# A change to a kernel

A Trainium2 kernel in raw Bass. Each change is traced through the code before it is run; then its result is given, and at the end why.

## The inputs

From the reference program:

~~~python
kernel_name = 'mk_metaformer_d1_conv_nhwc256_r4_9af472'
~~~

The reference program's inputs, by name, type and shape:

~~~text
x: float32 [2, 32, 32, 64]
L0_conv_W_prep: float32 [64, 1280]
L0_conv_b_prep: float32 [1280]
L0_conv_intrinsic: float32 [8, 15, 15, 65]
L0_conv_W_fin: float32 [256, 64]
L0_conv_b_fin: float32 [64]
L0_ffn_Wr: float32 [64, 8]
L0_ffn_br: float32 [8]
L0_ffn_ln_g: float32 [8, 64]
L0_ffn_ln_b: float32 [8, 64]
L0_ffn_W1: float32 [8, 64, 256]
L0_ffn_b1: float32 [8, 256]
L0_ffn_W2: float32 [8, 256, 64]
L0_ffn_b2: float32 [8, 64]
~~~

## The kernel

This version passes the check below. Parts that the changes do not touch are left out, as marked.

~~~python
from contextlib import ExitStack
import concourse.bass as bass
from concourse import mybir
F32 = mybir.dt.float32
F32R = mybir.dt.float32r
I32 = mybir.dt.int32
BF16 = mybir.dt.bfloat16
ALU = mybir.AluOpType
ACT = mybir.ActivationFunctionType
AX = mybir.AxisListType
P = 128
C = 64
NH, HD = 8, 32
WH = 8
WT = WH * WH
NW = 32
NPAIR = NW // 2
NG = NPAIR // 4
TOK = NW * WT
SIDE = 2 * WH - 1
NREL = SIDE * SIDE
NE, HID = 8, 256
EPS_C, EPS_T, EPS_S = 1e-6, 1e-5, 1e-5
QN, Q, K_, KM, V = range(5)
LAG = 16
KINDS = [QN, QN, KM, KM, Q, Q]
def key_tile(i):
    s, g = divmod(i, 2)
    return g, s
def stage_b():
    order = []
    for c in range(4):
        for tile, numbers in ((True, range(2)), (False, range(4)), (True, range(2, 8))):
            order += [(tile, c, i) for i in numbers]
    return order
def make_plan():
    plan = [(("b1",), 3, 1)] + [(("xt", j), (0, 1, 2, 7)[j], 1) for j in range(NG)]
    def prep(c, n):
        return [(("bd", c, n), 4 + n, 1)]
# ... lines 40 to 49 left out
    for step in range(LAG + NG * 4 + 2):
        plan += [(u, b, r) for u, b, r in pe_steps(step)]
    return plan
def pe_steps(t):
    s = []
    if t < NPAIR:
        if t == 0:
            s.append((("v", 0), 6, 1))
        s.append((("score", t), t % 2, 1))
        if t + 1 < NPAIR:
            s.append((("v", t + 1), 6, 1))
    if 1 <= t <= NPAIR:
        s.append((("o", t - 1), 2 + (t - 1) % 2, 1))
    if 2 <= t <= NPAIR + 1 and (t - 2) % 4 == 3:
        s.append((("ss", (t - 2) // 4), 4, 1))
    def late(lag, *uses):
        j, r = divmod(t - lag, 4)
        return [((use[0], j) + use[1:], bank, 1) for use, bank in uses] if r == 0 and 0 <= j < NG else []
    if t < LAG:
        s += late(6, (("st",), 5)) + late(10, (("on", 0), 7), (("on", 1), 5))
    s += late(15, (("lg",), 6)) + late(11, (("y",), 7))
    u = t - LAG
    if 0 <= u < 4 * NG:
        s += [(("h", 4 * u), (4 * u) % 3, 1), (("h", 4 * u + 1), (4 * u + 1) % 3, 1)]
    if t >= LAG:
        s += late(6, (("st",), 5)) + late(10, (("on", 0), 7))
    s += late(17, (("gt",), 6))
    if 1 <= u <= 4 * NG:
        s.append((("e", u - 1), 3 + (u - 1) % 2, 1))
    if t >= LAG:
        s += late(10, (("on", 1), 5))
    s += late(14, (("x2",), 6))
    if 0 <= u < 4 * NG:
        s += [(("h", 4 * u + 2), (4 * u + 2) % 3, 1), (("h", 4 * u + 3), (4 * u + 3) % 3, 1)]
    if 1 <= u <= 4 * NG:
        s.append((("gb", u - 1), 5, 1))
    if 0 <= u < 4 * NG:
        s.append((("e part", u), 3 + u % 2, 0))
    return s + late(LAG + 5, (("out",), 6))
def metaformer_kernel(nc, x, W_prep, b_prep, rel, rel0, W_fin, b_fin, Wr, br, ln_g, ln_b, W1, b1,
                      W2, b2, out):
    before, at_fill, at_drain = {}, {}, {}
# ... lines 92 to 99 left out
        before[use] = (bank, open_part.pop(bank, drains[bank]))
# ... lines 101 to 103 left out
    with ExitStack() as ctx:
        sem = lambda name: ctx.enter_context(nc.semaphore(name))
        bank_filled = [sem(f"bank{b}_filled") for b in range(8)]
        bank_drained = [sem(f"bank{b}_drained") for b in range(8)]
        PS = [ctx.enter_context(nc.psum_tensor(f"PS{b}", [P, 512], F32)) for b in range(8)]
        def filled(*use):
            return bank_filled[at_fill[use][0]], at_fill[use][1]
        def drained(*use):
            return bank_drained[at_drain[use][0]], at_drain[use][1]
        base = 16640
        arena = ctx.enter_context(nc.sbuf_tensor("arena", [P, (229344 - base - 512) // 4], F32))
        cursor = [base]
        def sb(name, shape, dt=F32, at=None):
            size = 2 if dt == BF16 else 4
            for n in shape[1:]:
                size *= n
            size = -(-size // 32) * 32
            where = at if at is not None else cursor
            t = nc.alloc_sbuf_tensor_at(name, shape, dt, offset=where[0])
            where[0] += size
            return t
        XR = sb("XR", [P, NPAIR, C])
        W2s = sb("W2s", [P, 16, C])
        KT = sb("KT", [P, 2, TOK])
        XC = sb("XC", [P, TOK], F32R)
        WVH = sb("WVH", [P, 256], F32R)
        WVL = sb("WVL", [P, 256], F32R)
        WF = sb("WF", [P, 2, C])
        IDN = sb("IDN", [P, P])
        IDB = sb("IDB", [P, P], BF16)
        ONES2 = sb("ONES2", [P, 32])
        SEL = sb("SEL", [24, 4, P], BF16)
        TRI = sb("TRI", [P, NE, NE], BF16)
        BP = sb("BP", [P, 10])
        B1 = sb("B1", [P, 16])
        B1P = sb("B1P", [P, 16])
        B2 = sb("B2", [P, 4])
        LNG = sb("LNG", [P, NE])
        BRB = sb("BRB", [P, NE])
        WRs = sb("WRs", [P, NE])
        WRR = sb("WRR", [P, 2, NE], F32R)
        MV = sb("MV", [P, NPAIR, 2])
        RZ = sb("RZ", [P, 3, NG, 4])
        NHALF = sb("NHALF", [P, 32])
        BNS = sb("BNS", [P, 4, 6])
        tn_at = [cursor[0]]
        TN = sb("TN", [P, NPAIR, 4, 2, WT])
        tm_at = [cursor[0]]
        TM = sb("TM", [P, P, WT])
        bd_at = [[cursor[0]], [cursor[0] + 32768]]
        BD = [sb(f"BD{n}", [P, 2, 4, 1024]) for n in range(2)]
        region = cursor[0]
        XN = sb("XN", [P, NPAIR, 2, C], at=tm_at)
        CEN = sb("CEN", [P, P], at=tm_at)
        LNB = sb("LNB", [C, NE], at=tm_at)
        BFB = sb("BFB", [P, C], at=tm_at)
        RB = sb("RB", [NH, NREL], at=tm_at)
        EB = sb("EB", [NH, WH, SIDE, WH], at=tm_at)
        VE = sb("VE", [P, NPAIR], at=tm_at)
        RS = sb("RS", [P, NPAIR], at=tm_at)
        RA = sb("RA", [P, NPAIR], at=tm_at)
        BNX = sb("BNX", [P, NPAIR, 6], at=tm_at)
        WARM = sb("WARM", [P, 1], at=tm_at)
        NB = sb("NB", [P, NPAIR], at=tm_at)
        WS = sb("WS", [P, 1280], at=tm_at)
        REL = sb("REL", [P, 2, 2, NREL], at=tm_at)
        PN = sb("PN", [P, 2, WH, SIDE, WH], at=tm_at)
        W1E = sb("W1E", [C, NE * HID], at=[tn_at[0]])
        SQ = sb("SQ", [P, NPAIR, 512], at=[tn_at[0]])
        r_at = [region]
        WHI = sb("WHI", [P, 1024], F32R, at=r_at)
        WLO = sb("WLO", [P, 1024], F32R, at=r_at)
        XS = sb("XS", [P, NW, WT], F32R, at=r_at)
        ab_at = [r_at[0]]
        PM = sb("PM", [P, 2, WH, SIDE, WH], at=r_at)
        BI = sb("BI", [P, 4, WT], at=r_at)
        stg1 = r_at[0] + 4 * 2048
        STG = [sb(f"STG{n}", [P, 2, 1024], at=r_at) for n in range(2)]
        late = [region]
        OR = sb("OR", [P, 8, 4, 2, HD + 1], at=late)
        ON = sb("ON", [P, 4, 2, 4, HD], at=late)
        ONT = sb("ONT", [P, 4, 2, P], at=late)
        VA = sb("VA", [P, 4, 4, 2], at=late)
        VB = sb("VB", [P, 4, 4, 2], at=late)
        RSC = sb("RSC", [P, 4, 4, 2], at=late)
        PX = sb("PX", [P, 4, NE], at=late)
        M1 = sb("M1", [P, 4], at=late)
        AR = sb("AR", [P, 4, NE], at=late)
        G3 = sb("G3", [P, 4, 3, NE], BF16, at=late)
        ab_at[0] = max(ab_at[0], late[0])
        SR = [sb(f"SR{n}", [P, 512], at=ab_at) for n in range(2)]
        ab_at[0] += 4096
        BV = [sb(f"BV{n}", [P, NH, 2, HD + 1], at=ab_at) for n in range(3)]
# ... lines 197 to 199 left out
        SSB = sb("SSB", [P, 512], at=rest)
        LG = sb("LG", [P, 4, NE], at=rest)
        PR = sb("PR", [P, 4, NE], at=rest)
        Z = sb("Z", [P, 4, C], at=rest)
        Z2 = sb("Z2", [P, 4, 2, C], at=rest)
        CG = sb("CG", [P, 4, NE, NE], at=rest)
        CE = sb("CE", [P, 4, NE, NE], BF16, at=rest)
# ... lines 207 to 211 left out
        GT = sb("GT", [24, TOK], BF16, at=bd_at[0])
        HR = [sb(f"HR{n}", [P, 512], at=bd_at[1]) for n in range(4)]
        GB = [sb(f"GB{n}", [P, 512], at=bd_at[1]) for n in range(2)]
        AC = [sb(f"AC{n}", [P, 512], at=bd_at[1]) for n in range(2)]
        GM = sb("GM", [P, 512], at=bd_at[1])
        scratch = nc.dram_tensor("bias_rows", [NH, WH, SIDE * WH], F32).ap()
# ... lines 218 to 232 left out
        consts_ready = sem("consts_ready")
# ... lines 234 to 260 left out
        g3_ready = sem("g3_ready")
        w1h_ready = sem("w1h_ready")
        w1l_ready = sem("w1l_ready")
        down_done = sem("down_done")
        gate_done = sem("gate_done")
        xb_ready = sem("xb_ready")
        def moved(c):
            return bd_in[c % 2], 4 * 16 * (c // 2 + 1)
        N_SMALL = 9
        ZERO = [BD[n][:, :, :, :].rearrange("p g h o -> p (g h o)") for n in range(2)]
        ZEROS = (7, 5)
        block = ctx.enter_context(nc.Block())
        @block.sync
        def _(sp):
            for j in range(NG):
                sp.dma_start(XR[:, 4 * j:4 * j + 4, :], x[:, 4 * j:4 * j + 4, :]).then_inc(x_in[j], 16)
            sp.dma_start(WS[0:C, :], W_prep).then_inc(wprep_in, 16)
            sp.dma_start(WS[C:P, :], W_prep).then_inc(wprep_in, 16)
            sp.dma_start(BP[:, :], b_prep).then_inc(bp_in, 16)
            sp.dma_start(W1E[:, :].rearrange("p (e h) -> p e h", e=NE), W1).then_inc(w1e_in, 16)
            sp.dma_start(REL[:, 0, :, :], rel[:, 0, :, :]).then_inc(reln_in, 16)
            sp.dma_start(REL[:, 1, :, :], rel[:, 1, :, :]).then_inc(relm_in, 16)
            sp.dma_start(B1[:, :], b1).then_inc(b1_in, 16)
            for dst, src in ((B2[:, :], b2), (LNG[0:C, :], ln_g), (LNG[C:P, :], ln_g),
                             (BFB[:, :], b_fin.partition_broadcast(P)),
                             (BRB[:, :], br.partition_broadcast(P)), (WRs[0:C, :], Wr), (WRs[C:P, :], Wr),
                             (WF[:, :, :], W_fin), (W2s[:, :, :], W2)):
                sp.dma_start(dst, src).then_inc(small_in, 16)
            for c in range(6):
                for n in range(4):
                    sp.wait_ge(*drained("bd", c, n))
                if c < 2:
                    sp.wait_ge(bd_zeroed[c], ZEROS[c])
                else:
                    sp.wait_ge(*filled("t", 8 * (c - 2) + 7))
                for h in range(4):
                    r = slice(HD * h, HD * h + HD)
                    sp.dma_start(BD[c % 2][r, :, h, :], STG[c % 2][r, :, :]).then_inc(bd_in[c % 2], 16)
                if c == 1:
                    sp.wait_ge(bias_rows, 1)
                    sp.dma_start(scratch, EB[:, :, :, :].rearrange("h j r c -> h j (r c)")).then_inc(bias_out, 16)
                    sp.wait_ge(bias_out, 16)
                    for g in range(2):
                        for oy in range(WH):
                            lo = (WH - 1 - oy) * WH
                            src = scratch[4 * g:4 * g + 4, :, lo:lo + WT].rearrange("h j i -> j h i")
                            r0 = g * C + oy * WH
                            sp.dma_start(BI[r0:r0 + WH, :, :], src).then_inc(bias_in, 16)
            sp.wait_ge(*filled("score", NPAIR // 2 - 1))
            for half in range(2):
                if half:
                    sp.wait_ge(w1l_ready, 4)
                for d in range(2):
                    sp.dma_start(W1R[d * C:d * C + C, :, :], W1[:, 4 * half:4 * half + 4, :]).then_inc(w1r_in, 16)
            for j in range(NG):
                sp.wait_ge(*drained("out", j))
                sp.dma_start(out[:, 4 * j:4 * j + 4, :], XR[:, 4 * j:4 * j + 4, :]).then_inc(result_out, 16)
            sp.wait_ge(result_out, 16 * NG)
        NDVE = 3
        @block.gpsimd
        def _(pool):
            n = [0]
            def step(ins):
                n[0] += 1
                ins.then_inc(pool_step, 1)
                pool.wait_ge(pool_step, n[0])
# ... lines 327 to 342 left out
            step(pool.memset(CEN[C:P, C:P], -1.0 / WT))
            pool.wait_ge(consts_ready, 1)
            pool.tensor_tensor(CEN[:, :], CEN[:, :], IDN[:, :], ALU.add).then_inc(consts_ready, 1)
            pool.wait_ge(relm_in, 16)
            for ij in range(WH):
                src = REL[:, 1, :, :].rearrange("p g (r c) -> p g r c", c=SIDE)
                pool.tensor_copy(PM[:, :, ij, :, :], src[:, :, :, WH - 1 - ij:2 * WH - 1 - ij]).then_inc(pm_ready, 1)
            pool.wait_ge(small_in, 16 * N_SMALL)
            pool.wait_ge(xn_ready, NDVE)
            pool.wait_ge(xn2_ready, NG - NDVE)
            nc.gpsimd.tensor_tensor(XR[:, :, :], XR[:, :, :], BFB[:, :].unsqueeze(1).to_broadcast([P, NPAIR, C]),
                                    ALU.add).then_inc(xb_ready, 1)
            pool.wait_ge(xb_ready, 1)
            step(pool.memset(ONES2[:, :], 0.0))
            step(pool.memset(ONES2[0:C, 0:1], 1.0))
            step(pool.memset(ONES2[C:P, 1:2], 1.0))
            step(pool.memset(SEL[:, :, :], 0.0))
            sel = SEL[:, :, :].rearrange("k p (d c) -> k p d c", d=2)
            for part in range(3):
                step(pool.affine_select(out=sel, in_=sel, compare_op=ALU.not_equal, fill=1.0, base=-NE * part,
                                        pattern=[[-2, 4], [-1, 2], [0, C]], channel_multiplier=1))
            step(pool.memset(TRI[:, :, :], 1.0))
            step(pool.affine_select(out=TRI[:, :, :], in_=TRI[:, :, :], compare_op=ALU.is_gt, fill=0.0, base=0,
                                    pattern=[[1, NE], [-1, NE]], channel_multiplier=0))
            pool.tensor_copy(IDB[:, :], IDN[:, :]).then_inc(consts_ready, 1)
# ... lines 368 to 374 left out
            G = nc.gpsimd
            for t in range(NPAIR + 12):
                j, r = divmod(t - 6, 4)
                if r == 0 and 0 <= j < NG:
                    pool.wait_ge(*drained("st", j))
                    vb = VB[:, :, :, :].rearrange("p q h g -> p (q h g)")
                    step(G.tensor_scalar(vb, vb, 0.0, 1.0 / (WT - 1), ALU.max, ALU.mult))
# ... lines 382 to 386 left out
                j, r = divmod(t - 12, 4)
                if r == 0 and 0 <= j < NG:
# ... lines 389 to 399 left out
                    pool.wait_ge(rz_ready, 3 * j + 2)
                    G.tensor_tensor(work, work, r2, ALU.mult).then_inc(rz_ready, 1)
                    pool.wait_ge(rz_ready, 3 * j + 3)
        @block.tensor
        def _(pe):
            def begin(*use):
                bank, count = before[use]
                if count:
                    pe.wait_ge(bank_drained[bank], count)
                return PS[bank]
            def end(ins, *use):
                ins.then_inc(bank_filled[at_fill[use][0]], 1)
            def shift_bias(experts):
                for e in experts:
                    for c in range(2):
                        m = nc.tensor.matmul(PS[3][:, 2 * e + c:2 * e + c + 1],
                                             W1E[:, e * HID + c * P:e * HID + c * P + P],
                                             LNB[:, e:e + 1], start=True, stop=True)
                return m
# ... lines 419 to 429 left out
            def centred(j):
                if j == 0:
                    pe.wait_ge(consts_ready, 2)
                ps = begin("xc", j)
                for n in range(4):
                    m = nc.tensor.matmul(ps[:, n * P:n * P + P],
                                         XN[:, 4 * j + n, :, :].rearrange("p d c -> p (d c)"), CEN[:, :],
                                         start=True, stop=True)
                end(m, "xc", j)
            def keys(g, s):
                ps = begin("k", g, s)
                end(project(ps, K_, g, XS[:, 8 * s:8 * s + 8, :]), "k", g, s)
            def project(ps, kind, g, moving):
                col = kind * 256 + g * P
                nc.tensor.matmul(ps[:, :], WHI[:, col:col + P], moving, start=True, stop=False)
                return nc.tensor.matmul(ps[:, :], WLO[:, col:col + P], moving, start=False, stop=True)
            def prep(c, n):
                g, s = divmod(n, 2)
                half = c % 2
                if KINDS[c] == Q:
                    w0 = 16 * half + 8 * s
                    moving = XS[:, w0:w0 + 8, :]
                else:
                    moving = XS[:, 16 * s:16 * s + 16, 32 * half:32 * half + 32]
                ps = begin("bd", c, n)
                end(project(ps, KINDS[c], g, moving), "bd", c, n)
# ... lines 456 to 498 left out
            def values(t):
                ps = begin("v", t)
                nc.tensor.matmul(ps[:, 0:256], XC[:, t * P:t * P + P], WVH[:, :], start=True, stop=False)
                end(nc.tensor.matmul(ps[:, 0:256], XC[:, t * P:t * P + P], WVL[:, :], start=False, stop=True), "v", t)
# ... lines 503 to 525 left out
            def weighted(t):
                pe.wait_ge(*drained("score", t))
                pe.wait_ge(*drained("v", t))
                ps = begin("o", t)
                for h in range(4):
                    for g in range(2):
                        dst = ps[g * C:g * C + C, h * 66:h * 66 + 66]
                        m = nc.tensor.matmul(dst, SR[t % 3][:, (2 * h + g) * C:(2 * h + g) * C + C],
                                             BV[t % 3][:, 4 * g + h, :, :].rearrange("p w d -> p (w d)"),
                                             start=True, stop=True)
                end(m, "o", t)
            def squares(j):
                pe.wait_ge(sq_ready, 4 * j + 4)
                ps = begin("ss", j)
                for q in range(4):
                    m = nc.tensor.matmul(ps[32 * q:32 * q + 32, :], ONES2[:, :], SQ[:, 4 * j + q, :],
                                         start=True, stop=True)
                end(m, "ss", j)
            def hidden(n):
                u, r = divmod(n, 4)
                j, ep = divmod(u, 4)
                c, d = divmod(r, 2)
                col = (2 * ep + d) * HID + c * P
                ps = begin("h", n)
                nc.tensor.matmul(ps[:, :], W1H[:, col:col + P], X2[:, j * 512:j * 512 + 512], start=True, stop=False)
                end(nc.tensor.matmul(ps[:, :], W1L[:, col:col + P], X2[:, j * 512:j * 512 + 512],
                                     start=False, stop=True), "h", n)
            def down(u, c):
                ep = u % 4
                pe.wait_ge(*drained("h", 4 * u + 2 * c))
                pe.wait_ge(*drained("h", 4 * u + 2 * c + 1))
                ps = begin("e part", u) if c == 0 else PS[before[("e", u)][0]]
                for d in range(2):
                    m = nc.tensor.matmul(ps[d * C:d * C + C, :], W2s[:, 2 * (2 * ep + d) + c, :],
                                         HR[(2 * c + d) % 4][:, :], start=(c == 0), stop=(c == 1),
                                         skip_group_check=True)
                m.then_inc(down_done if c == 0 else bank_filled[before[("e", u)][0]], 1)
            for t in range(LAG + 4 * NG + 2):
                for use, _, _ in pe_steps(t):
                    kind, a = use[0], use[1]
                    if kind == "v":
                        if a == 0:
                            pe.wait_ge(wvh_ready, 1)
                            pe.wait_ge(wvl_ready, 1)
                            pe.wait_ge(*drained("xc", NG - 1))
                        values(a)
                    elif kind == "score":
# ... lines 573 to 607 left out
                    elif kind == "lg":
                        if a == 0:
                            pe.wait_ge(wrr_ready, 1)
                        pe.wait_ge(*drained("x2", a))
                        ps = begin("lg", a)
                        for q in range(4):
# ... lines 614 to 624 left out
                    elif kind == "gt":
                        pe.wait_ge(g3_ready, a + 1)
                        ps = begin("gt", a)
                        half_words = ps[0:24, 0:256].bitcast(BF16)
                        for q in range(4):
                            m = nc.tensor.transpose(half_words[:, q * P:q * P + P],
                                                    G3[:, q, :, :].rearrange("p k e -> p (k e)"), IDB[:, :])
                        end(m, "gt", a)
                    elif kind == "gb":
                        if a % 4 == 0:
                            pe.wait_ge(*drained("gt", a // 4))
                        ps = begin("gb", a)
                        end(nc.tensor.matmul(ps[:, :], SEL[:, a % 4, :], GT[:, (a // 4) * 512:(a // 4) * 512 + 512],
                                             start=True, stop=True), "gb", a)
                    elif kind == "h":
# ... lines 640 to 642 left out
                        if a % 16 == 0:
                            pe.wait_ge(*drained("x2", a // 16))
                        hidden(a)
                    elif kind == "e part":
                        down(a, 0)
                    elif kind == "e":
                        down(a, 1)
                    elif kind == "out":
                        last = a == NG - 1
                        pe.wait_ge(gate_done, 3 * a + (2 if last else 3))
                        ps = begin("out", a)
                        for src in [AC[a % 2], GM] if last else [AC[a % 2]]:
                            if src is GM:
                                pe.wait_ge(*drained("e", 4 * NG - 1))
                            for q in range(4):
                                m = nc.tensor.matmul(ps[:, q * P:q * P + P], src[:, q * P:q * P + P], IDN[:, :],
# ... lines 659 to 662 left out
        def weight_steps(t):
            return {9: (0, 1), 10: (2, 3), 13: (4, 5), 14: (6, 7)}.get(t, ())
        def twice(x):
            return x.unsqueeze(1).to_broadcast([P, 2, C])
        def token_order(c, dst):
            return dst if KINDS[c] == Q else dst.rearrange("p (o w) -> p o w", w=NW)
        def stage(engine, add, c, n):
            g, s = divmod(n, 2)
            if c >= 2:
                engine.wait_ge(*moved(c - 2))
            engine.wait_ge(*filled("bd", c, n))
            bias = BP[:, 2 * KINDS[c] + g:2 * KINDS[c] + g + 1]
            if KINDS[c] == Q:
                last = add(STG[c % 2][:, g, 512 * s:512 * s + 512], PS[4 + n][:, :], bias)
            else:
                last = add(token_order(c, STG[c % 2][:, g, :])[:, :, 16 * s:16 * s + 16],
                           PS[4 + n][:, :].rearrange("p (w o) -> p o w", w=16), bias)
            last.then_inc(bank_drained[4 + n], 1)
        def move_tn(engine, copy, tile, g):
            o0 = 4 * tile
            engine.wait_ge(*filled("t", tile))
            for w in range(2):
                src = PS[tile % 4][g * C:g * C + C, :].rearrange("p (o h t w) -> p w h t o", o=4, h=4, w=2)[:, w]
                last = copy(TN[w * C:w * C + C, :, :, g, o0:o0 + 4].rearrange("p t h o -> p h t o"), src)
            last.then_inc(bank_drained[tile % 4], 1)
        @block.scalar
        def _(act):
            A = nc.scalar.activation
            def act_spread(dst, src, bias):
                return A(dst, src, ACT.Identity, bias=bias)
# ... lines 693 to 726 left out
            for j in range(NG):
                act.wait_ge(*filled("xc", j))
                A(XC[:, 512 * j:512 * j + 512], PS[4 + j][:, :], ACT.Copy).then_inc(xchi_ready, 1)
            act.wait_ge(small_in, 16 * N_SMALL)
            A(WVH[:, :], WS[:, V * 256:], ACT.Copy).then_inc(wvh_ready, 1)
            A(WRR[:, 0, :], WRs[:, :], ACT.Copy).then_inc(wrh_ready, 1)
            for tile, c, i in stage_b():
                if not tile:
# ... lines 735 to 737 left out
            def hidden_act(n):
                u, r = divmod(n, 4)
                ep = u % 4
                c, d = divmod(r, 2)
                col = 2 * (2 * ep + d) + c
                act.wait_ge(*filled("h", n))
                if n >= 4:
                    u0, c0 = divmod(n // 2 - 2, 2)
                    if c0:
                        act.wait_ge(*filled("e", u0))
                    else:
                        act.wait_ge(down_done, u0 + 1)
                b = n % 3
                A(HR[n % 4][:, :], PS[b][:, :], ACT.Gelu, bias=B1P[:, col:col + 1]).then_inc(bank_drained[b], 1)
            def high_half(t):
                j, r = divmod(t - 14, 4)
                if r == 0 and 0 <= j < NG:
                    act.wait_ge(*filled("x2", j))
                    A(X2[:, 512 * j:512 * j + 512], PS[6][:, :], ACT.Copy).then_inc(x2hi_ready, 1)
            def output_transposed(t):
                j, r = divmod(t - 10, 4)
                if r == 0 and 0 <= j < NG:
                    for half in range(2):
                        act.wait_ge(*filled("on", j, half))
                        if half == 0 and j >= 1:
                            act.wait_ge(*filled("y", j - 1))
                        for q in range(2):
                            src = PS[7 - 2 * half][:, 2 * q * P:2 * q * P + 2 * P]\
                                .rearrange("p (w g o) -> p g w o", w=2, g=2)
                            last = A(ONT[:, 2 * half + q, :, :].rearrange("p g (w o) -> p g w o", w=2), src, ACT.Copy)
                        last.then_inc(bank_drained[7 - 2 * half], 1)
            def spread_weights(t):
                j, r = divmod(t - 17, 4)
                if r == 0 and 0 <= j < NG:
                    act.wait_ge(*filled("gt", j))
                    A(GT[:, 512 * j:512 * j + 512], PS[6][0:24, 0:256].bitcast(BF16),
                      ACT.Copy).then_inc(bank_drained[6], 1)
            def router_tanh(t):
                j, r = divmod(t - 16, 4)
                if r == 0 and 0 <= j < NG:
                    act.wait_ge(arg_ready, j + 1)
                    A(PX[:, :, :], AR[:, :, :], ACT.Tanh).then_inc(tanh_ready, 1)
            for t in range(LAG + 4 * NG + 1):
                if t < NPAIR:
# ... lines 782 to 806 left out
                if 5 <= t and (t - 5) % 4 == 0 and (t - 5) // 4 < NG:
# ... lines 808 to 812 left out
                    act.wait_ge(*filled("ss", j))
                    A(SSB[:, :], PS[4][:, :], ACT.Copy).then_inc(bank_drained[4], 1)
                if t < LAG:
                    output_transposed(t)
# ... lines 817 to 824 left out
                if 0 <= u < 4 * NG:
                    if u == 0:
                        act.wait_ge(*filled("score", NPAIR - 1))
                        act.wait_ge(*drained("b1"))
                for n in range(4 * u, 4 * u + 4):
                    if n == 4 * u + 2:
                        if t >= LAG:
                            output_transposed(t)
                            high_half(t)
                        spread_weights(t)
                        router_tanh(t)
                    if 0 <= u < 4 * NG:
                        hidden_act(n)
                if 1 <= u <= 4 * NG:
                    if u >= 3:
                        act.wait_ge(*drained("e", u - 3))
                    act.wait_ge(*filled("gb", u - 1))
                    A(GB[(u - 1) % 2][:, :], PS[5][:, :], ACT.Copy).then_inc(bank_drained[5], 1)
        @block.vector
        def _(dve):
            n = [0]
            def step(ins):
                n[0] += 1
                ins.then_inc(dve_step, 1)
                dve.wait_ge(dve_step, n[0])
            V_ = nc.vector
            def inverse_root(y, v, work):
                step(V_.tensor_scalar(y.bitcast(I32), v.bitcast(I32), -0.5, float(0x5F3759DF), ALU.mult, ALU.add))
                for _ in range(3):
                    step(V_.scalar_tensor_tensor(out=work, in0=y, scalar=-0.5, in1=y, op0=ALU.mult, op1=ALU.mult))
                    step(V_.tensor_tensor(work, work, v, ALU.mult))
                    step(V_.scalar_tensor_tensor(out=y, in0=work, scalar=1.5, in1=y, op0=ALU.add, op1=ALU.mult))
            def moments(xin, j):
                for q in range(4):
                    last = V_.bn_stats(BNS[:, q, :], xin[:, q, :])
                step(last)
                for q in range(4):
                    last = V_.bn_aggr(MV[:, 4 * j + q, :], BNS[:, q, :])
                return last
            def normalise(dst, xin, root, j):
                for q in range(4):
                    last = V_.tensor_scalar(dst(q), xin(q), MV[:, 4 * j + q, 0:1], root(q), ALU.subtract, ALU.mult)
                return last
# ... lines 868 to 892 left out
            def dve_spread(dst, src, bias):
                return V_.tensor_scalar(dst, src, bias, None, ALU.add)
# ... lines 895 to 921 left out
            for is_tile, c, i in stage_b():
# ... lines 923 to 927 left out
                else:
# ... lines 929 to 936 left out
                    V_.tensor_tensor(TM[:, :, i0:i0 + 4].rearrange("p (h w) i -> p h w i", h=4),
                                     PS[tile % 4][:, :].rearrange("p (i h w) -> p h w i", i=4, h=4),
                                     bias.to_broadcast([P, 4, NW, 4]), ALU.add)\
                        .then_inc(bank_drained[tile % 4], 1)
            dve.wait_ge(*drained("t", 15))
            def score_variance(t):
                j, r = divmod(t - 6, 4)
                if r == 0 and 0 <= j < NG:
                    q0 = (4 * j) % 8
                    dve.wait_ge(*drained("o", 4 * j + 3))
                    sums = OR[:, q0:q0 + 4, :, :, HD].rearrange("p q h w -> p q (h w)")
                    step(V_.scalar_tensor_tensor(out=VA[:, :, :, :].rearrange("p q h w -> p q (h w)"), in0=sums,
                                                 scalar=-1.0 / WT, in1=sums, op0=ALU.mult, op1=ALU.mult))
                    if j >= 1:
                        dve.wait_ge(rsc_ready, j)
                    dve.wait_ge(*filled("st", j))
                    ss = PS[5][:, :].rearrange("p (h q r) -> p q h r", h=4, q=4)[:, :, :, 0:2]
                    V_.tensor_tensor(VB[:, :, :, :], ss, VA[:, :, :, :], ALU.add).then_inc(bank_drained[5], 1)
            for t in range(LAG + 4 * NG + 3):
                u = t - LAG - 2
                if 0 <= u < 4 * NG:
                    j, ep = divmod(u, 4)
                    if ep == 0 and j >= 2:
                        dve.wait_ge(*filled("out", j - 2))
                    dve.wait_ge(*drained("gb", u))
                    dve.wait_ge(*filled("e", u))
                    if u >= 2:
                        dve.wait_ge(gate_done, u - 1 - (u - 1) // 4)
                    b = 3 + u % 2
                    dst = AC[j % 2] if ep == 0 else GM
                    ins = V_.scalar_tensor_tensor(out=dst[:, :], in0=PS[b][:, :], scalar=B2[:, ep:ep + 1],
                                                  in1=GB[u % 2][:, :], op0=ALU.add, op1=ALU.mult)
                    ins.then_inc(bank_drained[b], 1)
                    if ep and u < 4 * NG - 1:
                        dve.wait_ge(*drained("e", u))
                        V_.tensor_tensor(AC[j % 2][:, :], AC[j % 2][:, :], GM[:, :], ALU.add).then_inc(gate_done, 1)
                j, r = divmod(t - LAG - 6, 4)
                if r == 0 and 0 <= j < NG:
# ... lines 975 to 977 left out
                    step(V_.tensor_tensor(y, parts[:, :, 0, :], y, ALU.add))
                    V_.tensor_tensor(y, parts[:, :, 1, :], y, ALU.add).then_inc(bank_drained[6], 1)
                if t < NPAIR:
                    if t == 0:
# ... lines 982 to 1000 left out
                if r == 0 and 0 <= j < NG:
                    q0 = (4 * j) % 8
                    dve.wait_ge(rsc_ready, j + 1)
                    if j >= 1:
                        dve.wait_ge(*filled("on", j - 1, 0))
                        dve.wait_ge(*filled("on", j - 1, 1))
                    for q in range(4):
                        V_.tensor_tensor(ON[:, q, :, :, :].rearrange("p w h d -> p h w d"),
                                         OR[:, q0 + q, :, :, 0:HD],
                                         RSC[:, q, :, :].unsqueeze(3).to_broadcast([P, 4, 2, HD]),
                                         ALU.mult).then_inc(on_ready, 1)
                j, r = divmod(t - 16, 4)
                if r == 0 and 0 <= j < NG:
                    dve.wait_ge(tanh_ready, j + 1)
                    step(V_.scalar_tensor_tensor(out=PR[:, :, :], in0=PX[:, :, :], scalar=1.0, in1=PR[:, :, :],
                                                 op0=ALU.add, op1=ALU.mult))
                    if j >= 1:
                        dve.wait_ge(*filled("gt", j - 1))
                    step(V_.tensor_copy(G3[:, :, 0, :], PR[:, :, :]))
                    step(V_.tensor_tensor(PR[:, :, :], PR[:, :, :], G3[:, :, 0, :], ALU.subtract))
                    step(V_.tensor_copy(G3[:, :, 1, :], PR[:, :, :]))
                    V_.tensor_tensor(G3[:, :, 2, :], PR[:, :, :], G3[:, :, 1, :], ALU.subtract).then_inc(g3_ready, 1)
                j, r = divmod(t - 12, 4)
                if r == 0 and 0 <= j < NG:
                    x1 = XR[:, 4 * j:4 * j + 4, :]
                    dve.wait_ge(*filled("y", j))
                    V_.tensor_tensor(x1, PS[7][:, 0:256].rearrange("p (q c) -> p q c", q=4), x1,
                                     ALU.add).then_inc(bank_drained[7], 1)
                    dve.wait_ge(*drained("y", j))
                    moments(x1, j).then_inc(mv_ready, 1)
                j, r = divmod(t - 13, 4)
                if r == 0 and 0 <= j < NG:
# ... lines 1033 to 1036 left out
                    if j >= 1:
                        dve.wait_ge(*filled("x2", j - 1))
                    V_.tensor_tensor(Z2[:, :, :, :], Z[:, :, :].unsqueeze(2).to_broadcast([P, 4, 2, C]),
                                     RZ[:, 1, j, :].unsqueeze(2).unsqueeze(3).to_broadcast([P, 4, 2, C]),
                                     ALU.mult).then_inc(z2_ready, 1)
                j, r = divmod(t - 14, 4)
                if r == 0 and 0 <= j < NG:
# ... lines 1044 to 1078 left out
def kernel(**inputs):
# ... lines 1080 to 1103 left out
    args = [nc.dram_tensor(f"in_{k}", v.shape, mybir.dt.from_np(v.dtype), kind="ExternalInput").ap()
            for k, v in arrays.items()]
    out = nc.dram_tensor("out", (P, NPAIR, C), F32, kind="ExternalOutput").ap()
# ... lines 1107 to 1111 left out
~~~

## The check

Each version is built for the chip and then run in the instruction-level simulator with its race detector on. The run must end, and the outputs must be finite and agree with the reference within bounds. A version can fail by a data race, a semaphore race, a deadlock, NaN or inf, wrong values, a read of memory that it has not written, or a refusal by the build. The simulator fills memory that was never written with NaN and refuses most reads of bytes that still belong to an earlier tile.

## Change 1, to the kernel above

~~~diff
--- before.py
+++ after.py
@@ -65,27 +65,17 @@
     def late(lag, *uses):
         j, r = divmod(t - lag, 4)
         return [((use[0], j) + use[1:], bank, 1) for use, bank in uses] if r == 0 and 0 <= j < NG else []
-    if t < LAG:
-        s += late(6, (("st",), 5)) + late(10, (("on", 0), 7), (("on", 1), 5))
-    s += late(15, (("lg",), 6)) + late(11, (("y",), 7))
     u = t - LAG
-    if 0 <= u < 4 * NG:
-        s += [(("h", 4 * u), (4 * u) % 3, 1), (("h", 4 * u + 1), (4 * u + 1) % 3, 1)]
-    if t >= LAG:
-        s += late(6, (("st",), 5)) + late(10, (("on", 0), 7))
-    s += late(17, (("gt",), 6))
-    if 1 <= u <= 4 * NG:
-        s.append((("e", u - 1), 3 + (u - 1) % 2, 1))
-    if t >= LAG:
-        s += late(10, (("on", 1), 5))
-    s += late(14, (("x2",), 6))
-    if 0 <= u < 4 * NG:
-        s += [(("h", 4 * u + 2), (4 * u + 2) % 3, 1), (("h", 4 * u + 3), (4 * u + 3) % 3, 1)]
-    if 1 <= u <= 4 * NG:
-        s.append((("gb", u - 1), 5, 1))
-    if 0 <= u < 4 * NG:
-        s.append((("e part", u), 3 + u % 2, 0))
-    return s + late(LAG + 5, (("out",), 6))
+    if u < 0:
+        return s + late(6, (("st",), 5)) + late(10, (("on", 0), 7), (("on", 1), 5)) + late(15, (("lg",), 6)) \
+            + late(11, (("y",), 7)) + late(14, (("x2",), 6))
+    if u < 4 * NG:
+        s += [(("h", 4 * u + k), k, 1) for k in range(4)]
+    s += late(10, (("on", 0), 7), (("on", 1), 6)) + late(15, (("lg",), 6))
+    product = [(("e", u - 1), 5 - (u - 1) % 2, 1)] if 1 <= u <= 4 * NG else []
+    gates = [(("gb", u - 1), 7, 1)] if 1 <= u <= 4 * NG else []
+    s += product + gates if u < 4 * NG else gates + product
+    return s + late(11, (("y",), 6)) + late(6, (("st",), 6)) + late(14, (("x2",), 6)) + late(LAG + 5, (("out",), 6))
 def metaformer_kernel(nc, x, W_prep, b_prep, rel, rel0, W_fin, b_fin, Wr, br, ln_g, ln_b, W1, b1,
                       W2, b2, out):
     before, at_fill, at_drain = {}, {}, {}
@@ -130,9 +120,7 @@
         WVL = sb("WVL", [P, 256], F32R)
         WF = sb("WF", [P, 2, C])
         IDN = sb("IDN", [P, P])
-        IDB = sb("IDB", [P, P], BF16)
         ONES2 = sb("ONES2", [P, 32])
-        SEL = sb("SEL", [24, 4, P], BF16)
         TRI = sb("TRI", [P, NE, NE], BF16)
         BP = sb("BP", [P, 10])
         B1 = sb("B1", [P, 16])
@@ -165,6 +153,7 @@
         BNX = sb("BNX", [P, NPAIR, 6], at=tm_at)
         WARM = sb("WARM", [P, 1], at=tm_at)
         NB = sb("NB", [P, NPAIR], at=tm_at)
+        PW = sb("PW", [P, 4, 4, 2, C], at=[tm_at[0]])
         WS = sb("WS", [P, 1280], at=tm_at)
         REL = sb("REL", [P, 2, 2, NREL], at=tm_at)
         PN = sb("PN", [P, 2, WH, SIDE, WH], at=tm_at)
@@ -189,7 +178,7 @@
         PX = sb("PX", [P, 4, NE], at=late)
         M1 = sb("M1", [P, 4], at=late)
         AR = sb("AR", [P, 4, NE], at=late)
-        G3 = sb("G3", [P, 4, 3, NE], BF16, at=late)
+        PG = [sb(f"PG{n}", [P, 4, NE], at=late) for n in range(2)]
         ab_at[0] = max(ab_at[0], late[0])
         SR = [sb(f"SR{n}", [P, 512], at=ab_at) for n in range(2)]
         ab_at[0] += 4096
@@ -209,8 +198,7 @@
         W1L = sb("W1L", [P, NE * HID], F32R, at=bd_at[0])
         X2 = sb("X2", [P, TOK], F32R, at=bd_at[0])
         W1R = sb("W1R", [P, 4, HID], at=bd_at[0])
-        GT = sb("GT", [24, TOK], BF16, at=bd_at[0])
-        HR = [sb(f"HR{n}", [P, 512], at=bd_at[1]) for n in range(4)]
+        HR = [sb(f"HR{n}", [P, 512], at=bd_at[1]) for n in range(8)]
         GB = [sb(f"GB{n}", [P, 512], at=bd_at[1]) for n in range(2)]
         AC = [sb(f"AC{n}", [P, 512], at=bd_at[1]) for n in range(2)]
         GM = sb("GM", [P, 512], at=bd_at[1])
@@ -258,10 +246,10 @@
         x2hi_ready = sem("x2hi_ready")
         arg_ready = sem("arg_ready")
         tanh_ready = sem("tanh_ready")
-        g3_ready = sem("g3_ready")
+        gates_ready = sem("gates_ready")
+        gates_wide = sem("gates_wide")
         w1h_ready = sem("w1h_ready")
         w1l_ready = sem("w1l_ready")
-        down_done = sem("down_done")
         gate_done = sem("gate_done")
         xb_ready = sem("xb_ready")
         def moved(c):
@@ -356,15 +344,9 @@
             step(pool.memset(ONES2[:, :], 0.0))
             step(pool.memset(ONES2[0:C, 0:1], 1.0))
             step(pool.memset(ONES2[C:P, 1:2], 1.0))
-            step(pool.memset(SEL[:, :, :], 0.0))
-            sel = SEL[:, :, :].rearrange("k p (d c) -> k p d c", d=2)
-            for part in range(3):
-                step(pool.affine_select(out=sel, in_=sel, compare_op=ALU.not_equal, fill=1.0, base=-NE * part,
-                                        pattern=[[-2, 4], [-1, 2], [0, C]], channel_multiplier=1))
             step(pool.memset(TRI[:, :, :], 1.0))
-            step(pool.affine_select(out=TRI[:, :, :], in_=TRI[:, :, :], compare_op=ALU.is_gt, fill=0.0, base=0,
-                                    pattern=[[1, NE], [-1, NE]], channel_multiplier=0))
-            pool.tensor_copy(IDB[:, :], IDN[:, :]).then_inc(consts_ready, 1)
+            pool.affine_select(out=TRI[:, :, :], in_=TRI[:, :, :], compare_op=ALU.is_gt, fill=0.0, base=0,
+                               pattern=[[1, NE], [-1, NE]], channel_multiplier=0).then_inc(consts_ready, 1)
             pool.wait_ge(*filled("t", 31))
             pool.wait_ge(*moved(4))
             for m, v in enumerate(BV):
@@ -373,7 +355,12 @@
                 pool.memset(v[C:P, :, 1, HD:HD + 1], 1.0).then_inc(bv_zeroed, 1)
                 pool.wait_ge(bv_zeroed, m + 1)
             G = nc.gpsimd
-            for t in range(NPAIR + 12):
+            def widen(j, ep):
+                if j >= 1:
+                    pool.wait_ge(*filled("gb", 4 * j - 4 + ep))
+                G.tensor_copy(PW[:, ep, :, :, :], PG[j % 2][:, :, 2 * ep:2 * ep + 2].unsqueeze(3)
+                              .to_broadcast([P, 4, 2, C])).then_inc(gates_wide, 1)
+            for t in range(NPAIR + 13):
                 j, r = divmod(t - 6, 4)
                 if r == 0 and 0 <= j < NG:
                     pool.wait_ge(*drained("st", j))
@@ -384,6 +371,12 @@
                         pool.wait_ge(on_ready, 4 * j)
                     G.tensor_tensor(RSC[:, :, :, :].rearrange("p q h g -> p (q h g)"), vb, NHALF[:, :],
                                     ALU.pow).then_inc(rsc_ready, 1)
+                j, r = divmod(t - 16, 4)
+                if r == 0 and 0 <= j < NG:
+                    if j == 0:
+                        pool.wait_ge(*filled("score", NPAIR - 1))
+                    pool.wait_ge(gates_ready, j + 1)
+                    widen(j, 0)
                 j, r = divmod(t - 12, 4)
                 if r == 0 and 0 <= j < NG:
                     pool.wait_ge(mv_ready, j + 1)
@@ -400,6 +393,10 @@
                     pool.wait_ge(rz_ready, 3 * j + 2)
                     G.tensor_tensor(work, work, r2, ALU.mult).then_inc(rz_ready, 1)
                     pool.wait_ge(rz_ready, 3 * j + 3)
+                j, r = divmod(t - 16, 4)
+                if r == 0 and 0 <= j < NG:
+                    for ep in range(1, 4):
+                        widen(j, ep)
         @block.tensor
         def _(pe):
             def begin(*use):
@@ -550,16 +547,17 @@
                 nc.tensor.matmul(ps[:, :], W1H[:, col:col + P], X2[:, j * 512:j * 512 + 512], start=True, stop=False)
                 end(nc.tensor.matmul(ps[:, :], W1L[:, col:col + P], X2[:, j * 512:j * 512 + 512],
                                      start=False, stop=True), "h", n)
-            def down(u, c):
+            def down(u):
                 ep = u % 4
-                pe.wait_ge(*drained("h", 4 * u + 2 * c))
-                pe.wait_ge(*drained("h", 4 * u + 2 * c + 1))
-                ps = begin("e part", u) if c == 0 else PS[before[("e", u)][0]]
-                for d in range(2):
-                    m = nc.tensor.matmul(ps[d * C:d * C + C, :], W2s[:, 2 * (2 * ep + d) + c, :],
-                                         HR[(2 * c + d) % 4][:, :], start=(c == 0), stop=(c == 1),
-                                         skip_group_check=True)
-                m.then_inc(down_done if c == 0 else bank_filled[before[("e", u)][0]], 1)
+                ps = begin("e", u)
+                for c in range(2):
+                    pe.wait_ge(*drained("h", 4 * u + 2 * c))
+                    pe.wait_ge(*drained("h", 4 * u + 2 * c + 1))
+                    for d in range(2):
+                        m = nc.tensor.matmul(ps[d * C:d * C + C, :], W2s[:, 2 * (2 * ep + d) + c, :],
+                                             HR[(4 * u + 2 * c + d) % 8][:, :], start=(c == 0), stop=(c == 1),
+                                             skip_group_check=True)
+                end(m, "e", u)
             for t in range(LAG + 4 * NG + 2):
                 for use, _, _ in pe_steps(t):
                     kind, a = use[0], use[1]
@@ -622,20 +620,13 @@
                             m = nc.tensor.transpose(ps[:, q * P:q * P + P],
                                                     Z2[:, q, :, :].rearrange("p d c -> p (d c)"), IDN[:, :])
                         end(m, "x2", a)
-                    elif kind == "gt":
-                        pe.wait_ge(g3_ready, a + 1)
-                        ps = begin("gt", a)
-                        half_words = ps[0:24, 0:256].bitcast(BF16)
+                    elif kind == "gb":
+                        pe.wait_ge(gates_wide, a + 1)
+                        ps = begin("gb", a)
                         for q in range(4):
-                            m = nc.tensor.transpose(half_words[:, q * P:q * P + P],
-                                                    G3[:, q, :, :].rearrange("p k e -> p (k e)"), IDB[:, :])
-                        end(m, "gt", a)
-                    elif kind == "gb":
-                        if a % 4 == 0:
-                            pe.wait_ge(*drained("gt", a // 4))
-                        ps = begin("gb", a)
-                        end(nc.tensor.matmul(ps[:, :], SEL[:, a % 4, :], GT[:, (a // 4) * 512:(a // 4) * 512 + 512],
-                                             start=True, stop=True), "gb", a)
+                            m = nc.tensor.transpose(ps[:, q * P:q * P + P],
+                                                    PW[:, a % 4, q, :, :].rearrange("p d c -> p (d c)"), IDN[:, :])
+                        end(m, "gb", a)
                     elif kind == "h":
                         if a == 0:
                             pe.wait_ge(w1h_ready, NE)
@@ -643,10 +634,8 @@
                         if a % 16 == 0:
                             pe.wait_ge(*drained("x2", a // 16))
                         hidden(a)
-                    elif kind == "e part":
-                        down(a, 0)
                     elif kind == "e":
-                        down(a, 1)
+                        down(a)
                     elif kind == "out":
                         last = a == NG - 1
                         pe.wait_ge(gate_done, 3 * a + (2 if last else 3))
@@ -741,14 +730,10 @@
                 c, d = divmod(r, 2)
                 col = 2 * (2 * ep + d) + c
                 act.wait_ge(*filled("h", n))
-                if n >= 4:
-                    u0, c0 = divmod(n // 2 - 2, 2)
-                    if c0:
-                        act.wait_ge(*filled("e", u0))
-                    else:
-                        act.wait_ge(down_done, u0 + 1)
-                b = n % 3
-                A(HR[n % 4][:, :], PS[b][:, :], ACT.Gelu, bias=B1P[:, col:col + 1]).then_inc(bank_drained[b], 1)
+                if n >= 8:
+                    act.wait_ge(*filled("e", u - 2))
+                b = n % 4
+                A(HR[n % 8][:, :], PS[b][:, :], ACT.Gelu, bias=B1P[:, col:col + 1]).then_inc(bank_drained[b], 1)
             def high_half(t):
                 j, r = divmod(t - 14, 4)
                 if r == 0 and 0 <= j < NG:
@@ -759,19 +744,14 @@
                 if r == 0 and 0 <= j < NG:
                     for half in range(2):
                         act.wait_ge(*filled("on", j, half))
+                        b = before[("on", j, half)][0]
                         if half == 0 and j >= 1:
                             act.wait_ge(*filled("y", j - 1))
                         for q in range(2):
-                            src = PS[7 - 2 * half][:, 2 * q * P:2 * q * P + 2 * P]\
+                            src = PS[b][:, 2 * q * P:2 * q * P + 2 * P]\
                                 .rearrange("p (w g o) -> p g w o", w=2, g=2)
                             last = A(ONT[:, 2 * half + q, :, :].rearrange("p g (w o) -> p g w o", w=2), src, ACT.Copy)
-                        last.then_inc(bank_drained[7 - 2 * half], 1)
-            def spread_weights(t):
-                j, r = divmod(t - 17, 4)
-                if r == 0 and 0 <= j < NG:
-                    act.wait_ge(*filled("gt", j))
-                    A(GT[:, 512 * j:512 * j + 512], PS[6][0:24, 0:256].bitcast(BF16),
-                      ACT.Copy).then_inc(bank_drained[6], 1)
+                        last.then_inc(bank_drained[b], 1)
             def router_tanh(t):
                 j, r = divmod(t - 16, 4)
                 if r == 0 and 0 <= j < NG:
@@ -826,20 +806,18 @@
                     if u == 0:
                         act.wait_ge(*filled("score", NPAIR - 1))
                         act.wait_ge(*drained("b1"))
-                for n in range(4 * u, 4 * u + 4):
-                    if n == 4 * u + 2:
-                        if t >= LAG:
-                            output_transposed(t)
-                            high_half(t)
-                        spread_weights(t)
-                        router_tanh(t)
-                    if 0 <= u < 4 * NG:
+                    for n in range(4 * u, 4 * u + 4):
                         hidden_act(n)
+                if t >= LAG:
+                    output_transposed(t)
+                    router_tanh(t)
                 if 1 <= u <= 4 * NG:
                     if u >= 3:
                         act.wait_ge(*drained("e", u - 3))
                     act.wait_ge(*filled("gb", u - 1))
-                    A(GB[(u - 1) % 2][:, :], PS[5][:, :], ACT.Copy).then_inc(bank_drained[5], 1)
+                    A(GB[(u - 1) % 2][:, :], PS[7][:, :], ACT.Copy).then_inc(bank_drained[7], 1)
+                if t >= LAG:
+                    high_half(t)
         @block.vector
         def _(dve):
             n = [0]
@@ -950,8 +928,9 @@
                     if j >= 1:
                         dve.wait_ge(rsc_ready, j)
                     dve.wait_ge(*filled("st", j))
-                    ss = PS[5][:, :].rearrange("p (h q r) -> p q h r", h=4, q=4)[:, :, :, 0:2]
-                    V_.tensor_tensor(VB[:, :, :, :], ss, VA[:, :, :, :], ALU.add).then_inc(bank_drained[5], 1)
+                    b = before[("st", j)][0]
+                    ss = PS[b][:, :].rearrange("p (h q r) -> p q h r", h=4, q=4)[:, :, :, 0:2]
+                    V_.tensor_tensor(VB[:, :, :, :], ss, VA[:, :, :, :], ALU.add).then_inc(bank_drained[b], 1)
             for t in range(LAG + 4 * NG + 3):
                 u = t - LAG - 2
                 if 0 <= u < 4 * NG:
@@ -962,7 +941,7 @@
                     dve.wait_ge(*filled("e", u))
                     if u >= 2:
                         dve.wait_ge(gate_done, u - 1 - (u - 1) // 4)
-                    b = 3 + u % 2
+                    b = 5 - u % 2
                     dst = AC[j % 2] if ep == 0 else GM
                     ins = V_.scalar_tensor_tensor(out=dst[:, :], in0=PS[b][:, :], scalar=B2[:, ep:ep + 1],
                                                   in1=GB[u % 2][:, :], op0=ALU.add, op1=ALU.mult)
@@ -1012,20 +991,17 @@
                 j, r = divmod(t - 16, 4)
                 if r == 0 and 0 <= j < NG:
                     dve.wait_ge(tanh_ready, j + 1)
-                    step(V_.scalar_tensor_tensor(out=PR[:, :, :], in0=PX[:, :, :], scalar=1.0, in1=PR[:, :, :],
-                                                 op0=ALU.add, op1=ALU.mult))
-                    if j >= 1:
-                        dve.wait_ge(*filled("gt", j - 1))
-                    step(V_.tensor_copy(G3[:, :, 0, :], PR[:, :, :]))
-                    step(V_.tensor_tensor(PR[:, :, :], PR[:, :, :], G3[:, :, 0, :], ALU.subtract))
-                    step(V_.tensor_copy(G3[:, :, 1, :], PR[:, :, :]))
-                    V_.tensor_tensor(G3[:, :, 2, :], PR[:, :, :], G3[:, :, 1, :], ALU.subtract).then_inc(g3_ready, 1)
+                    if j >= 2:
+                        dve.wait_ge(gates_wide, 4 * j - 4)
+                    V_.scalar_tensor_tensor(out=PG[j % 2][:, :, :], in0=PX[:, :, :], scalar=1.0, in1=PR[:, :, :],
+                                            op0=ALU.add, op1=ALU.mult).then_inc(gates_ready, 1)
                 j, r = divmod(t - 12, 4)
                 if r == 0 and 0 <= j < NG:
                     x1 = XR[:, 4 * j:4 * j + 4, :]
                     dve.wait_ge(*filled("y", j))
-                    V_.tensor_tensor(x1, PS[7][:, 0:256].rearrange("p (q c) -> p q c", q=4), x1,
-                                     ALU.add).then_inc(bank_drained[7], 1)
+                    b = before[("y", j)][0]
+                    V_.tensor_tensor(x1, PS[b][:, 0:256].rearrange("p (q c) -> p q c", q=4), x1,
+                                     ALU.add).then_inc(bank_drained[b], 1)
                     dve.wait_ge(*drained("y", j))
                     moments(x1, j).then_inc(mv_ready, 1)
                 j, r = divmod(t - 13, 4)
~~~

### Trace

1. Diff in order.
   - `pe_steps` tail rewritten: h on banks 0..3; e on 5/4; gb on 7; late on at 7 and 6; late st, y, x2, lg and out on 6. "e part" and "gt" are gone.
   - `IDB`, `SEL`, `G3`, `GT` dropped. `PW` added over WS/REL, `PG` two slots, `HR` eight slots.
   - Semaphores: `g3_ready` and `down_done` out, `gates_ready` and `gates_wide` in.
   - GpSimd: third `consts_ready` increment moves to the TRI select; `widen` added.
   - PE: `down` whole; gb is four transposes of PW.
   - ACT: HR wait, bank lookup, order of tanh and copies. DVE: bank lookups, PG write.

2. Plan against drains. h(n) fills bank k = n%4, and ACT uses `b = n % 4`. e(0) is at 5-0 = 5 and e(1) at 4; DVE uses `b = 5 - u % 2`, giving 5 and 4, and e(15) gives 4 on both sides. gb fills 7 and ACT increments `bank_drained[7]`. st, on and y take their bank from `before`. x2, lg and out stay on 6. No increment goes to a wrong bank.

3. Space. The fixed part loses 256 + 1024 bytes. In `late`, G3's 192 bytes become PG's 256, so BV starts 64 bytes later: `late` ends at 17568, SR0 and SR1 end at 21664, BV starts at 25760 and three of 2112 bytes end at 32096, inside STG0 (25088..33280). SR0 and SR1 stay inside PM (16384..24064), below BI. On bd_at[1], 8·2048 + 4096 + 4096 + 2048 = 26624, under BD1's 32768. PW is at 14432 from TM's start and 8192 long, ending 22624, inside TM's 32768. Nothing spills into BD.

4. Does PW overwrite live TM, WS or REL? The first widen follows `pool.wait_ge(*filled("score", NPAIR - 1))`. The PE's matmuls complete in order, as the Trainium skill's TensorE page says, so all TM readers on PE are done. WVH's copy from WS, behind `wvh_ready`, precedes v(0), and XR work is elsewhere. The score body is partly left out, but nothing printed reads TM later.

5. PW and PG reuse. widen(0,ep) needs no old reader. widen(1,0) waits filled gb(0), widen(3,3) waits gb(11): exactly the prior reader of that ep. `gates_wide` is raised once per widen, so gb(a) waits a+1 and widen order j,ep is a = 4j+ep. PG[0] for j=2 waits `gates_wide` 4, which means all of j=0 was read. PG is read only after `gates_ready` j+1. Closed.

6. Operands and values. PW slice per q is [128,128] fp32 with fp32 IDN, output [128,128] fp32 in one bank: 4·128 = 512 columns. Row d·64+c gets the gate of expert 2ep+d, as SEL gave. GpSimd touches only SBUF. The copy shapes are both [P,4,2,64]. All legal.

7. PX and PR after the dropped step. The last reader of PX no longer has a DVE wait. ACT's next tanh waits for `arg_ready`, raised in a later lg turn. VectorE is strict FIFO per the Trainium skill's TensorE page, and `moments` already waits only on the last of four bn_stats. The PX reuse is ordered in that sense.

8. HR slots. h(8) overwrites HR[0], last read by e(0); ACT waits filled e(u-2 = 0). h(63) at u=15 waits e(13), whose HR indices include 55%8 = 7. `down` uses (4u+2c+d)%8, matching n%8. GB slots: u=3 waits drained e(0) before gb(2) overwrites GB[0]. Fine.

9. Cycle hunt, t=16 and 17. PE: o(15), h0..h3, then ss(3), h4..h7, e0, gb0. ACT at 16 now runs all four Gelus before tanh(0). h3 begins on bank 3, last held by o(15). Does o(15)'s drain sit behind tanh(0) in DVE order? DVE waits `tanh_ready` 1 in its t=16 body. The o drain is in left-out lines (DVE 982 to 1000 or ACT 782 to 824); either place could come before tanh at t=16, and the printed lines do not put it after. This is an open exposure, not a fault shown.

10. Pool at t=16: gates_ready 1 comes from DVE t=16; then mv_ready 2 from y(1), issued by PE at t=15; then widen(0,1..3). gb0 needs only widen(0,0). At t=20 widen(1,3) waits gb(3), PE's t=20, which needs gates_wide 4, e3 and x2(1), none behind this pool turn. The loop bound NPAIR+13 reaches t=28, where j=3 is widened before gb(12) at t=29.

11. t=18. PE: h8..h11, on(2,0) bank 7, on(2,1) bank 6, e1, gb1, st(3) bank 6, x2(1) bank 6. ACT: h8..h11, the two on drains, gb1, then `high_half`: the same order. DVE: e0 first, then st(3). PE now issues st(3) after on(2,*), earlier it was before. If DVE calls `score_variance(18)` ahead of the ON production for j=2, it waits filled st(3) while PE waits `on_ready`: a cycle. The call site is in left-out lines; a def suggests it may be called in more than one place, as `output_transposed` is. Not decidable from print.

12. t=19 to 22. lg(1) on 6 waits x2(1) drained at DVE t=18; y(2) on 6 waits lg drained at DVE t=19; DVE takes y(2) at t=20. out(0) on 6 at t=21 waits gate_done 3, DVE t=21 (u=3), which needs gb3 and e3 from PE t=20. DVE drains out(0) at t=22 near its head, then on(3,1) uses the bank. No cycle there.

13. End. t=32: gb15 before e15. DVE needs both; ACT drains gb15 at t=32 inside range 33. out(3) at t=33 waits gate_done 11, then drained e15. Closes. For `consts_ready`, the count still reaches 3, now with TRI complete.

14. Weighing. Data order, values, space and operands close in print. The riskiest new access is widen's write of PW over TM, closed by `filled("score", NPAIR - 1)`. What remains is a possible hang from the st/on order at t=18 or the o(15) drain, both resting on unseen lines. The forecast is a pass, with deadlock as the main alternative.

Verdict before the run: it passes the check (chance of passing: 66 in 100).

### Result

The version passed the check. It also gave the right result on a Trainium2 chip.

## Why change 1 passed

A near version deadlocked:

~~~text
DeadlockException: Deadlock detected!
simulate(): machine quiescent with 14 timeline(s) still parked — deadlock:
  Core 0: ACT waits for PE, PE waits for ACT.
  Core 0: ACT is stuck at I-2336 (Activation, kernel.py:818): bank7_filled (Sem107) is 16 and must be >= 17. PE I-1528 (Matmult, kernel.py:627) would add 1, but comes 3 instructions after I-1525, where PE is stuck; 15 more instructions would add to it.
  Core 0: PE is stuck at I-1525 (Matmult, kernel.py:627): bank7_drained (Sem115) is 15 and must be >= 16. ACT I-2336 (Activation, kernel.py:818) would add 1, but ACT is stuck at it; 16 more instructions would add to it.
[cut]
~~~

From that version to this one:

~~~diff
--- before.py
+++ after.py
@@ -72,9 +72,9 @@
     if u < 4 * NG:
         s += [(("h", 4 * u + k), k, 1) for k in range(4)]
-    s += late(10, (("on", 0), 7), (("on", 1), 6)) + late(15, (("lg",), 6)) + late(11, (("y",), 7))
+    s += late(10, (("on", 0), 7), (("on", 1), 6)) + late(15, (("lg",), 6))
     product = [(("e", u - 1), 5 - (u - 1) % 2, 1)] if 1 <= u <= 4 * NG else []
     gates = [(("gb", u - 1), 7, 1)] if 1 <= u <= 4 * NG else []
     s += product + gates if u < 4 * NG else gates + product
-    return s + late(6, (("st",), 6)) + late(14, (("x2",), 6)) + late(LAG + 5, (("out",), 6))
+    return s + late(11, (("y",), 6)) + late(6, (("st",), 6)) + late(14, (("x2",), 6)) + late(LAG + 5, (("out",), 6))
 def metaformer_kernel(nc, x, W_prep, b_prep, rel, rel0, W_fin, b_fin, Wr, br, ln_g, ln_b, W1, b1,
                       W2, b2, out):
@@ -1000,6 +1000,7 @@
                     x1 = XR[:, 4 * j:4 * j + 4, :]
                     dve.wait_ge(*filled("y", j))
-                    V_.tensor_tensor(x1, PS[7][:, 0:256].rearrange("p (q c) -> p q c", q=4), x1,
-                                     ALU.add).then_inc(bank_drained[7], 1)
+                    b = before[("y", j)][0]
+                    V_.tensor_tensor(x1, PS[b][:, 0:256].rearrange("p (q c) -> p q c", q=4), x1,
+                                     ALU.add).then_inc(bank_drained[b], 1)
                     dve.wait_ge(*drained("y", j))
                     moments(x1, j).then_inc(mv_ready, 1)
~~~

The riskiest place is the order of `y` against `gb`. The rule comes from the code: `begin` on a bank waits for its previous drain. DVE's t=20 body starts with `dve.wait_ge(*drained("gb", u))`, u=2, and only later drains `y(2)`.

In the near version PE at t=19 fills bank 7 with `y(2)`, then begins `gb(2)` on the same bank. `gb(2)` needs `y(2)` drained, that drain follows DVE's wait for `gb(2)` drained, and ACT drains `gb(2)` only once it is filled.

Recounted, bank 7 has 8 early fills (xt, six bd, xc), then on, y, on, y, `gb(0)`, `on(2,0)`, `gb(1)`: 15. `y(2)` is the 16th and `gb(2)` the 17th. The message agrees: filled 16, needs 17; drained 15, needs 16. It names ACT's drain as the missing one. That `y(2)`'s drain on DVE is the 16th is likely, since DVE is not in the printed part.

Here `late(11, (("y",), 6))` stands after `gates`, and DVE drains through `b = before[("y", j)][0]`. So on bank 7 `gb(2)` waits only for `gb(1)`, and `y(2)` waits for `lg(1)`, drained likely in DVE's t=19 body. Whether the bank or the position alone would suffice was not run.

The trace in hindsight. Step 12 came nearest to deciding it: it placed `y(2)` on bank 6 behind `lg` and its drain at DVE t=20. It never set that drain against DVE's earlier wait for `gb(2)`, which is the real danger. Steps 3, 5, 8, 10 and 13 recount correctly. Step 9 (drain of `o(15)`), step 11 (call site of `score_variance`), step 7 (who raises `arg_ready`) and the `x2` and `lg` drains in step 12 rested on left-out lines. The pass settles the two doubts about a hang, in steps 9 and 11, for this version.

To carry over. When PSUM uses are moved to shared banks in a hand-ordered schedule, check for each pair of neighbours on a bank whether the engine that drains the first waits, earlier in its own order, for the second to be drained.
